# A change to a kernel

A Trainium2 kernel in raw Bass. Each change is traced through the code before it is run; then its result is given, and at the end why.

## The inputs

From the reference program:

~~~python
kernel_name = 'mk_adaln_d2_jaxref_r4_f7faf7'
~~~

The reference program's inputs, by name, type and shape:

~~~text
L0_attn_x: float32 [8, 512, 256]
L0_attn_Wqkv: float32 [768, 256]
L0_attn_Wproj: float32 [256, 256]
L0_attn_bproj: float32 [256]
L0_ffn_centroids: float32 [8, 256]
L0_ffn_ln_g: float32 [8, 256]
L0_ffn_ln_b: float32 [8, 256]
L0_ffn_w1: float32 [8, 1024, 256]
L0_ffn_b1: float32 [8, 1024]
L0_ffn_w2: float32 [8, 256, 1024]
L0_ffn_b2: float32 [8, 256]
L0_c: float32 [8, 256]
L0_wmod: float32 [256, 1536]
L1_attn_Wq: float32 [256, 256]
L1_attn_Wk: float32 [256, 256]
L1_attn_Wv: float32 [256, 256]
L1_attn_Wfc: float32 [256, 256]
L1_ffn_Wg: float32 [256, 8]
L1_ffn_W1: float32 [8, 256, 512]
L1_ffn_W2: float32 [8, 512, 256]
L1_c: float32 [8, 256]
L1_wmod: float32 [256, 1536]
~~~

## The kernel

This version passes the check below. Parts that the changes do not touch are left out, as marked.

~~~python
from contextlib import ExitStack
import numpy as np
import concourse.bass as bass
from concourse import mybir
ALU = mybir.AluOpType
ACT = mybir.ActivationFunctionType
AX = mybir.AxisListType
F32 = mybir.dt.float32
I32 = mybir.dt.int32
U32 = mybir.dt.uint32
P = 128
B, S, D = 8, 512, 256
T = B * S
NT = T // P
TB = S // P
C = D // P
H, HD = 16, 16
E = 8
F0, F1 = 1024, 512
NTILE = NT + E - 1
# ... lines 21 to 28 left out
    before = (p[:, None] < p[None, :])
# ... lines 30 to 39 left out
def two_layer_kernel(nc, a, dbg=None):
    ctx = ExitStack()
    with ctx:
        def sbuf(name, cols, dt=F32):
            return ctx.enter_context(nc.sbuf_tensor(name, [P, cols], dt))
        def sem(name):
            return ctx.enter_context(nc.semaphore(name))
        x = sbuf("x", NT * D)
        rows = sbuf("rows", NT * D)
        wlo = sbuf("wlo", 16384)
        whi = sbuf("whi", 16384)
# ... lines 51 to 53 left out
        slot_i = sbuf("slot_i", NT, I32)
        weight = sbuf("weight", NT)
# ... lines 56 to 60 left out
        small = sbuf("small", 96)
# ... lines 62 to 64 left out
        idx = [sbuf(f"idx{i}", 1, I32) for i in range(2)]
        psall = ctx.enter_context(nc.psum_tensor("psall", [P, 8 * 512], F32))
        ps = [psall[:, i * 512:(i + 1) * 512] for i in range(8)]
        x3 = x[:, :].rearrange("p (t d) -> p t d", d=D)
# ... lines 69 to 72 left out
        ident, before, ones, blocks = (cst[:, i * P:(i + 1) * P] for i in range(4))
# ... lines 74 to 85 left out
        slots_in = nc.dram_tensor("slots_in", [NTILE * P, D], F32).ap()
        slots_out = nc.dram_tensor("slots_out", [NTILE * P, D], F32).ap()
        s_x, s_cst, s_w1, s_w2, s_wa, s_modbc = (sem(n) for n in ("s_x", "s_cst", "s_w1", "s_w2", "s_wa", "s_modbc"))
        s_zero, s_scat, s_l1w, s_bias = (sem(n) for n in ("s_zero", "s_scat", "s_l1w", "s_bias"))
        class Chain:
            def __init__(self, eng, name):
                self.eng, self.sem, self.base, self.n, self.off = eng, sem(name), 0, 0, 0
            def put(self, ins):
                ins.then_inc(self.sem, 1)
                self.n += 1
                return ins
            def sync(self):
                self.eng.wait_ge(self.sem, self.off + (self.base + self.n))
            def do(self, ins):
                self.put(ins)
                self.sync()
            def loop(self, i, per):
                self.base, self.n, self.off, self.per = self.base + self.n, 0, i * per, per
            def end(self, times):
                assert self.n == self.per, f"marks in the body: {self.n}, not {self.per}"
                self.base, self.n, self.off = self.base + self.n * times, 0, 0
        def settle(eng):
            eng.nop(nofuse=True)
        def bc_mid(ap, n):
            return ap.unsqueeze(1).broadcast_to([ap.shape[0], n, ap.shape[1]])
        def bc_last(ap, n):
            return ap.unsqueeze(2).broadcast_to([ap.shape[0], ap.shape[1], n])
        cv = Carve(whi)
        wmod = cv(2 * C * 6 * D).rearrange("p (l c n) -> p l c n", l=2, c=C)
        cT = cv(2 * C * B)
        sgm = cv(2 * C * B)
# ... lines 117 to 123 stand in the diff
            @block.sync
            def _(eng):
                eng.dma_start(cT, a["cT"]).then_inc(s_c, 16)
# ... lines 127 to 139 stand in the diff
                eng.activation(sgm, cT, ACT.Exp, scale=-1.0).then_inc(s_e, 1)
            @block.vector
            def _(eng):
                ch = Chain(eng, "s_v0")
                eng.memset(zeros, 0.0).then_inc(s_z, 1)
# ... lines 145 to 147 left out
                ch.do(eng.tensor_scalar(sgm, sgm, 1.0, None, ALU.add))
                ch.do(eng.reciprocal(sgm, sgm))
                eng.tensor_tensor(cT, cT, sgm, ALU.mult).then_inc(s_sc, 1)
                eng.wait_ge(s_mm, 1)
                for n in range(6):
                    ch.put(eng.tensor_copy(mr[0:B, n * 512:(n + 1) * 512], ps[n][0:B, :]))
                ch.put(eng.tensor_copy(modT[:, :], ps[6][:, 0:2 * 12 * B]))
                ch.sync()
                for part in (CA, CB):
                    ch.put(eng.tensor_scalar(mr3[0:B, :, part, :], mr3[0:B, :, part, :], 1.0, None, ALU.add))
                    ch.put(eng.tensor_scalar(modT4[:, :, 2 * part:2 * part + 2, :],
                                             modT4[:, :, 2 * part:2 * part + 2, :], 1.0, None, ALU.add))
                ga3, gs3 = (g[0:B, :].rearrange("p (l d) -> p l d", l=2) for g in (g_abs, g_sgn))
# ... lines 161 to 166 left out
                eng.memset(small[:, 0:1], 0.0).then_inc(s_mr, 1)
            @block.tensor
            def _(eng):
                eng.wait_ge(s_sc, 1)
                c4 = cT.rearrange("p (l c b) -> p l c b", l=2, c=C)
                for l in range(2):
                    for n in range(3):
                        for c in range(C):
                            eng.matmul(ps[3 * l + n][0:B, :], c4[:, l, c, :], wmod[:, l, c, n * 512:(n + 1) * 512],
                                       start=c == 0, stop=c == C - 1)
                    for j in range(12):
                        for c in range(C):
                            last = eng.matmul(ps[6][:, (l * 12 + j) * B:(l * 12 + j + 1) * B],
                                              wmod[:, l, c, j * P:(j + 1) * P], c4[:, l, c, :],
                                              start=c == 0, stop=c == C - 1)
                last.then_inc(s_mm, 1)
        cv = Carve(whi)
# ... lines 184 to 206 left out
        def load_modbc(eng, parts):
            for n, (l, j) in enumerate(parts):
                eng.dma_start(modbc[:, :, n, :],
                              mod_rows4[:, l, j, :].unsqueeze(0).broadcast_to([P, B, D])).then_inc(s_modbc, 16)
        names = "mv1 rs1 n nT hT q eq phiq kv ek phik kvo kvm att o oT oTc pr pa mv2 rs2 h mv3 rs3 n2 hTT hTc aff key gh gx"
        ev = {n: sem("a_" + n) for n in names.split()}
        def run(eng, stages, ch=None, per=0):
            def step(s):
                for lag, stage in stages:
                    if not isinstance(s, int) or 0 <= s - lag < B:
                        stage(s - lag)
            step(0)
            step(1)
            with eng.Fori(2, B) as s:
                if ch:
                    ch.loop(s - 2, per)
                step(s)
                if ch:
                    ch.end(B - 2)
            step(B)
            step(B + 1)
        def wait_prev(eng, s, b, per=1):
            if not (isinstance(b, int) and b == 0):
                eng.wait_ge(s, b * per)
        with nc.Block() as block:
            @block.sync
            def _(eng):
                eng.dma_start(wqkv, a["wqkv0"]).then_inc(s_wa, 16)
                eng.dma_start(wproj, a["wproj0"]).then_inc(s_wa, 16)
# ... lines 236 to 241 stand in the diff
            def _(eng):
                ch = Chain(eng, "s_va")
                eng.wait_ge(s_x, 16)
                eng.wait_ge(s_cst, 16)
                def xk(b):
                    return [x3[:, bass.ds(b * TB + k, 1), :].rearrange("p o d -> p (o d)") for k in range(TB)]
                def mb(b, j):
                    return modbc[:, bass.ds(b, 1), j, :].broadcast_to([P, TB, D])
                def then(b, name, ins):
                    ins.then_inc(ev[name], 1)
                    eng.wait_ge(ev[name], b + 1)
                def moments(b, which, tiles):
                    st_, mv_, _ = stat_sets[which - 1]
                    settle(eng)
                    for k, ap in enumerate(tiles):
                        last = eng.bn_stats(st_[:, 6 * k:6 * k + 6], ap)
                    ch.do(last)
                    settle(eng)
                    for k in range(TB):
                        last = eng.bn_aggr(mv_[:, 2 * k:2 * k + 2], st_[:, 6 * k:6 * k + 6])
                    last.then_inc(ev[f"mv{which}"], 1)
                def normalize(b, which, outs, ins):
# ... lines 264 to 271 left out
                def norm_x(b):
                    wait_prev(eng, ev["nT"], b)
                    normalize(b, 1, [n3[:, k, :] for k in range(TB)], xk(b)).then_inc(ev["n"], 1)
# ... lines 275 to 280 left out
                def phi_k(b, tiles):
                    for k in tiles:
                        eng.wait_ge(ev["ek"], b * TB + (k + 1))
                        ch.do(eng.tensor_scalar(fk3[:, k, :], fk3[:, k, :], 1.0, None, ALU.min))
                        eng.scalar_tensor_tensor(fk3[:, k, :], ps[k % 2][:, 0:D], 0.0, fk3[:, k, :], ALU.max, ALU.add).then_inc(ev["phik"], 1)
                def mask_kv(b):
                    eng.wait_ge(ev["kvo"], b + 1)
                    wait_prev(eng, ev["att"], b)
                    for c in range(C):
                        eng.tensor_tensor(kvm[c][:, 0:P], ps[2 + c][:, 0:P], blocks, ALU.mult)
                        last = eng.tensor_scalar(kvm[c][:, P:PW], head_of, ps[2 + c][:, P:P + 1], None, ALU.mult)
                    last.then_inc(ev["kvm"], 1)
                def divide(b):
# ... lines 294 to 296 left out
                    out = fk.rearrange("p (k c h d) -> p c k h d", k=TB, c=C, d=HD)
                    for c in range(C):
                        last = eng.tensor_scalar(dens[:, c], att[:, c, :, P:PW], ATT_EPS, None, ALU.add)
                    ch.do(last)
                    ch.do(eng.reciprocal(den_sb, den_sb))
                    for c in range(C):
                        last = eng.tensor_tensor(out[:, c], att[:, c, :, 0:P].rearrange("p k (h d) -> p k h d", d=HD),
                                                 dens[:, c].unsqueeze(3).broadcast_to([P, TB, PH, HD]), ALU.mult)
# ... lines 305 to 310 stand in the diff
                    ch.do(eng.tensor_tensor(h3, h3, mb(b, 0), ALU.mult))
                    xb = x3[:, bass.ds(b * TB, TB), :]
                    ch.do(eng.tensor_tensor(xb, xb, h3, ALU.add))
                def stats_sum(b):
                    moments(b, 2, xk(b))
                def norm_h(b):
                    _, mv_, rs_ = stat_sets[1]
                    c1, s1 = (modbc[:, bass.ds(b, 1), j, :].rearrange("p o d -> p (o d)") for j in (1, 2))
                    eng.wait_ge(ev["rs2"], b + 1)
                    for k, xt in enumerate(xk(b)):
                        last = eng.scalar_tensor_tensor(h3[:, k, :], xt, mv_[:, 2 * k:2 * k + 1], c1, ALU.subtract, ALU.mult)
                    ch.do(last)
                    for k in range(TB):
                        last = eng.scalar_tensor_tensor(h3[:, k, :], h3[:, k, :], rs_[:, k:k + 1], s1, ALU.mult, ALU.add)
                    then(b, "h", last)
                    moments(b, 3, [h3[:, k, :] for k in range(TB)])
                def norm_rows(b):
                    normalize(b, 3, [rows3[:, bass.ds(b * TB + k, 1), :].rearrange("p o d -> p (o d)") for k in range(TB)],
                              [h3[:, k, :] for k in range(TB)]).then_inc(ev["n2"], 1)
                def keep_scores(b):
# ... lines 331 to 338 stand in the diff
            @block.gpsimd
            def _(eng):
                eng.wait_ge(s_modbc, 64)
                def add_h(b):
                    eng.wait_ge(ev["n2"], b + 1)
                    eng.wait_ge(ev["hTT"], b + 1)
                    eng.tensor_tensor(h3, h3, modbc[:, bass.ds(b, 1), 3, :].broadcast_to([P, TB, D]), ALU.mult).then_inc(ev["gh"], 1)
                    eng.wait_ge(ev["gh"], b + 1)
                    xb = x3[:, bass.ds(b * TB, TB), :]
                    eng.tensor_tensor(xb, xb, h3, ALU.add).then_inc(ev["gx"], 1)
                run(eng, [(2, add_h)])
            @block.scalar
            def _(eng):
                eng.preload_act_table_set("natural_log_exp_and_others")
                s_ln = [sem(f"a_ln{i}") for i in range(3)]
                def rstd_of(which):
                    _, mv_, rs_ = stat_sets[which - 1]
                    def stage(b):
                        eng.wait_ge(ev[f"mv{which}"], b + 1)
                        var = mv_.rearrange("p (k s) -> p k s", s=2)[:, :, 1]
                        eng.activation(rs_, var, ACT.Ln, bias=eps_t[:, :]).then_inc(s_ln[which - 1], 1)
                        eng.wait_ge(s_ln[which - 1], b + 1)
                        eng.activation(rs_, rs_, ACT.Exp, scale=-0.5).then_inc(ev[f"rs{which}"], 1)
# ... lines 362 to 376 left out
                def keep_kv(tiles):
                    def stage(b):
                        for k in tiles:
                            eng.wait_ge(ev["kv"], b * TB + (k + 1))
                            if k == 0:
                                wait_prev(eng, ev["kvo"], b)
                                wait_prev(eng, ev["oT"], b)
                            eng.activation(vs4[:, k, :, 0:P], ps[k % 2][:, D:2 * D].rearrange("p (c n) -> p c n", c=C), ACT.Copy)
                            eng.activation(fk3[:, k, :], ps[k % 2][:, 0:D], ACT.Exp).then_inc(ev["ek"], 1)
# ... lines 386 to 400 left out
            def _(eng):
                eng.wait_ge(s_cst, 16)
                eng.wait_ge(s_wa, 64)
# ... lines 404 to 412 left out
                def turn(src, at, ready, done, freed):
                    def stage(b):
                        eng.wait_ge(ev[ready], b + 1)
                        freed(b)
                        for k in range(TB):
                            for c in range(C):
                                last = eng.transpose(ps[at + c][:, k * P:(k + 1) * P], src[:, k, c * P:(c + 1) * P], ident)
                        last.then_inc(ev[done], 1)
# ... lines 421 to 461 left out
        cv = Carve(whi)
        onehot, eqx, rank, tt, incl, tmp = (cv(NT * E) for _ in range(6))
        gtx, thr_b, sel = (cv(NT * E) for _ in range(3))
        mx, amin, anyt = cv(NT), cv(NT), cv(NT)
# ... lines 466 to 482 left out
        def choose(eng, ch):
# ... lines 484 to 486 left out
            ch.do(eng.tensor_reduce(amin, te(eqx), AX.X, ALU.min))
            return eng.tensor_tensor(te(onehot), bc_mid(iota_e, NT), bc_last(amin, E), ALU.is_equal)
        def place(eng, ch):
            prefix_dve(eng, ch)
            total = incl.rearrange("p (e t) -> p e t", e=E)[:, :, NT - 1]
            ch.do(eng.tensor_scalar(cnt_i, total, float(P - 1), None, ALU.add))
            ch.do(eng.tensor_scalar(cnt_i, cnt_i, 7, None, ALU.arith_shift_right))
            ch.do(eng.tensor_copy(tiles_f, cnt_i))
            ch.do(eng.tensor_tensor_scan(tiles_incl, ones[:, 0:E], tiles_f, 0.0, ALU.mult, ALU.add))
            ch.do(eng.tensor_tensor(tiles_f, tiles_incl, tiles_f, ALU.subtract))
            ch.do(eng.tensor_scalar(tiles_f, tiles_f, float(P), None, ALU.mult))
            ch.do(eng.tensor_tensor(te(rank), te(rank), bc_mid(tiles_f, NT), ALU.add))
            ch.do(eng.tensor_tensor(rank, rank, onehot, ALU.mult))
            ch.do(eng.tensor_reduce(amin, te(rank), AX.X, ALU.add))
            ch.put(eng.tensor_copy(slot_i[:, :], amin))
            ch.do(eng.tensor_tensor(te(cmp), bc_last(tile_no, E), bc_mid(tiles_incl, NTILE + 1), ALU.is_ge))
            ch.do(eng.tensor_reduce(texp_f, te(cmp), AX.X, ALU.add))
            ch.put(eng.tensor_scalar(tile_expert[:, :], texp_f, float(E - 1), None, ALU.min))
            ch.sync()
        def scatter_rows(eng, first):
            for t in range(NT):
                eng.indirect_dma_start(slots_in, bass.IndirectOffsetOnAxis(slot_i[:, t:t + 1].bitcast(U32), 0), rows3[:, t, :], None,
# ... lines 509 to 515 stand in the diff
                choose(eng, ch).then_inc(p_one, 1)
                eng.wait_ge(p_pre, 1)
                place(eng, ch)
                eng.memset(small[:, 0:1], 0.0).then_inc(p_plan, 1)
                eng.wait_ge(p_exp, 1)
                ch.do(eng.tensor_scalar(weight[:, :], weight[:, :], 1.0, None, ALU.add))
                ch.do(eng.reciprocal(weight[:, :], weight[:, :]))
            @block.scalar
            def _(eng):
                eng.wait_ge(p_one, 1)
                eng.activation(weight[:, :], mx, ACT.Exp, scale=-1.0).then_inc(p_exp, 1)
            @block.tensor
            def _(eng):
                eng.wait_ge(p_one, 1)
                prefix_pe(eng, onehot).then_inc(p_pre, 1)
            @block.gpsimd
            def _(eng):
                eng.wait_ge(p_plan, 1)
                scatter_rows(eng, 0)
        class Tile:
            def __init__(self, i, at):
                self.j, self.par, self.pairs = i * 2 + at, at % 2, i + at // 2
# ... lines 538 to 540 left out
        def pipeline(eng, stages, head, count=NTILE):
# ... lines 542 to 553 left out
        def expert_stage(tag, cv, w_up, w_down, nf, prep_in, hidden_act, finish, waits):
# ... lines 555 to 560 left out
            e_ = {n: sem(f"{tag}_{n}") for n in "tin inT up hid tr act dn out".split()}
            s_in = [sem(f"{tag}_in{i}") for i in range(2)]
            s_st = [sem(f"{tag}_st{i}") for i in range(2)]
# ... lines 564 to 566 left out
            head = 6
            def expert_of(eng, t):
                return eng.value_load(tile_expert[0:1, bass.ds(t.j, 1)], min_val=0, max_val=E - 1)
            with nc.Block() as block:
                @block.sync
                def _(eng):
                    waits(eng, "sync")
                    def load(t):
                        if t.after(2):
                            eng.wait_ge(e_["tin"], t.j - 1)
                        eng.dma_start(xin[t.par], in_d[bass.ds(t.j, 1)].rearrange("o p d -> p (o d)")).then_inc(s_in[t.par], 16)
                    pipeline(eng, [(0, load)], head)
                @block.gpsimd
                def _(eng):
                    def store(t):
                        eng.wait_ge(e_["out"], t.j + 1)
                        eng.dma_start(out_d[bass.ds(t.j, 1)].rearrange("o p d -> p (o d)"), fout[t.par]).then_inc(s_st[t.par], 16)
                    pipeline(eng, [(3, store)], head)
                    for par in range(2):
                        eng.wait_ge(s_st[par], 16 * ((NTILE + 1 - par) // 2))
# ... lines 587 to 626 left out
                def _(eng):
                    waits(eng, "scalar")
                    def act_in(t):
                        e = expert_of(eng, t)
                        eng.wait_ge(e_["tin"], t.j + 1)
                        if t.after(2):
                            eng.wait_ge(e_["up"], t.j - 1)
                        settle(eng)
                        prep_in(eng, e, inT[t.par], b_in).then_inc(e_["inT"], 1)
                    def act_hidden(t):
                        e = expert_of(eng, t)
                        eng.wait_ge(e_["tr"], t.j + 1)
                        if t.after(2):
                            eng.wait_ge(e_["dn"], t.j - 1)
                        settle(eng)
                        hidden_act(eng, e, hidT[t.par], b_tr).then_inc(e_["act"], 1)
                    pipeline(eng, [(0, act_in), (2, act_hidden)], head)
                @block.vector
                def _(eng):
                    waits(eng, "vector")
                    def copy_hidden(t):
                        eng.wait_ge(e_["up"], t.j + 1)
                        if t.after(2):
                            eng.wait_ge(e_["tr"], t.j - 1)
                        for n in range(nbank):
                            last = eng.tensor_copy(hid[t.par][:, n * 512:(n + 1) * 512], b_up[n][:, :])
                        last.then_inc(e_["hid"], 1)
                    def out_rows(t):
                        e = expert_of(eng, t)
                        eng.wait_ge(e_["dn"], t.j + 1)
                        if t.after(2):
                            eng.wait_ge(s_st[t.par], t.pairs * 16)
                        finish(eng, e, fout[t.par], b_dn[t.par]).then_inc(e_["out"], 1)
                    pipeline(eng, [(1, copy_hidden), (3, out_rows)], head)
        cv = Carve(rows)
        g0T = cv(C * E).rearrange("p (c e) -> p c e", c=C)
        be0T = cv(C * E).rearrange("p (c e) -> p c e", c=C)
        b1T = cv(F0 // P * E).rearrange("p (f e) -> p f e", e=E)
# ... lines 665 to 671 stand in the diff
                eng.dma_start(b2bc, a["b2"].unsqueeze(0).broadcast_to([P, E, D])).then_inc(s_bias, 16)
            else:
# ... lines 674 to 680 stand in the diff
                                      scale=g0T[:, c, bass.ds(e, 1)], bias=be0T[:, c, bass.ds(e, 1)])
            return last
        def relu0(eng, e, dst, banks):
            for f in range(F0 // P):
                last = eng.activation(dst[:, f * P:(f + 1) * P], banks[f // 4][:, (f % 4) * P:(f % 4 + 1) * P], ACT.Relu,
                                      bias=b1T[:, f, bass.ds(e, 1)])
            return last
        def finish0(eng, e, dst, bank):
            return eng.tensor_tensor(dst, bank[:, 0:D], b2bc[:, bass.ds(e, 1), :].rearrange("p o d -> p (o d)"), ALU.add)
        expert_stage("f0", cv, wlo[:, :].rearrange("p (e c n) -> p e c n", e=E, c=C),
                     whi[:, :].rearrange("p (e f n) -> p e f n", e=E, n=D), F0 // P, prep0, relu0, finish0, waits0)
        GR = P // 8
        cv = Carve(whi)
        modbc = cv(B * 4 * D).rearrange("p (b j d) -> p b j d", b=B, d=D)
# ... lines 695 to 701 left out
        cw = Carve(wlo)
        qk16 = [cw(4 * 8 * P).rearrange("p (n t) -> p n t", n=4 * 8) for _ in range(2)]
        qg = [cw(H * P).rearrange("p (t h) -> p t h", t=P) for _ in range(2)]
        h1s, h1T, tmp1, tmp2 = cw(D), cw(D), cw(D), cw(D)
        vp = [cw(GR * (HD + 1)).rearrange("p (g n) -> p g n", g=GR) for _ in range(2)]
        sc = [cw(GR * 32).rearrange("p (g n) -> p g n", n=32) for _ in range(2)]
        fin = [vs[:, 0:D], vs[:, D:2 * D]]
        vrow, orow = vs[:, 2 * D:3 * D], vs[:, 3 * D:4 * D]
        oc = extra[:, 0:D].rearrange("p (g d) -> p g d", g=GR)
        ln1, ln2 = ([(small[:, o:o + 6], small[:, o + 6:o + 8], small[:, o + 8:o + 9]) for o in at] for at in ((0, 9), (18, 27)))
        mx1, rs1 = small[:, 64:80], small[:, 80:96]
        b_s = psall[:, 0:4 * 512].rearrange("p (g n) -> p g n", g=GR)
        b_qk, b_turn, b_o, b_v = ps[4], ps[5], ps[6], ps[7]
        b_pv = b_o[:, 0:GR * (HD + 1)].rearrange("p (g n) -> p g n", g=GR)
# ... lines 716 to 718 left out
        v_d = nc.dram_tensor("v_turn", [NT, P, D], F32).ap()
        o_d = [nc.dram_tensor(f"o_turn{i}", [P, D], F32).ap() for i in range(2)]
        class Token:
            def __init__(self, i, at):
                self.t, self.par, self.pairs, self.b = i * 4 + at, at % 2, i * 2 + at // 2, i + at // 4
                self.static = isinstance(i, int)
            def after(self, n):
                return not self.static or self.t >= n
            def wait(self, eng, s, ahead):
# ... lines 728 to 747 stand in the diff
        s_gat = [sem(f"s_gat{i}") for i in range(2)]
        s_qst, s_qld, s_vld, s_ost, s_old = (sem(n) for n in ("s_qst", "s_qld", "s_vld", "s_ost", "s_old"))
        s_vone, s_ebz = sem("s_vone"), sem("s_ebz")
        with nc.Block() as block:
            @block.sync
            def _(eng):
                eng.dma_start(wqkv1, a["wqkv1"]).then_inc(s_wa, 16)
                eng.dma_start(wfc, a["wfc"]).then_inc(s_wa, 16)
                eng.dma_start(wg, a["wg"]).then_inc(s_wa, 16)
                eng.dma_start(mask, a["mask"]).then_inc(s_wa, 16)
                load_modbc(eng, [(0, GB), (1, GA), (1, CB), (1, SB_)])
                def store_qkv(t):
                    eng.wait_ge(c_["qke"], t.t + 1)
                    eng.dma_start(qk_d[t.par].rearrange("(c p) t -> p c t", p=P), qkT.rearrange("p (c t) -> p c t", c=4)).then_inc(s_qst, 16)
                    settle(eng)
                    eng.dma_start(v_d[bass.ds(t.t, 1)].rearrange("o p d -> (o p) d"), vrow).then_inc(s_qst, 16)
                def load_qk(t):
                    eng.wait_ge(s_qst, t.t * 32 + 32)
                    settle(eng)
                    t.wait(eng, c_["ss"], -2)
                    eng.dma_start(qk16[t.par][0:HD], qk_d[t.par].rearrange("(n d) t -> d n t", d=HD)).then_inc(s_qld, 16)
# ... lines 769 to 776 left out
                def store_o(t):
                    eng.wait_ge(c_["oc"], t.t + 1)
                    eng.dma_start(o_d[t.par].rearrange("(g t) (h d) -> (t h) g d", g=GR, d=HD), oc).then_inc(s_ost, 16)
# ... lines 780 to 784 left out
                token_pipeline(eng, [(8, store_o), (8, load_o), (6, load_v), (2, store_qkv), (2, load_qk)])
            @block.gpsimd
            def _(eng):
                eng.memset(vp[0][:, :, HD:HD + 1], 1.0)
                eng.memset(vp[1][:, :, HD:HD + 1], 1.0).then_inc(s_vone, 1)
                eng.memset(ebd[0], 0.0)
                eng.memset(ebd[1], 0.0).then_inc(s_ebz, 1)
                eng.wait_ge(s_wa, 128)
                def gather(t):
                    if t.after(2):
                        eng.wait_ge(c_["f"], t.t - 1)
                    eng.tensor_copy(idx[t.par][:, :], slot_i[:, bass.ds(t.t, 1)]).then_inc(c_["gi"], 1)
                    eng.wait_ge(c_["gi"], t.t + 1)
                    settle(eng)
                    eng.indirect_dma_start(fin[t.par], None, slots_out, bass.IndirectOffsetOnAxis(idx[t.par][:, :].bitcast(U32), 0),
                                           bounds_check=NTILE * P - 1, oob_is_err=False).then_inc(s_gat[t.par], 16)
                def mask_scores(t):
                    eng.wait_ge(c_["comp"], t.t + 1)
                    s3 = sc[t.par]
                    eng.tensor_tensor(s3, s3, bc_mid(mask, GR), ALU.add).then_inc(c_["msk"], 1)
# ... lines 805 to 837 stand in the diff
                        eng.wait_ge(c_["nT"], t.t)
                    eng.tensor_scalar(n1, xt(t), ln1[t.par][1][:, 0:1], ln1[t.par][2], ALU.subtract, ALU.mult).then_inc(c_["n"], 1)
                def norm2(t):
                    eng.wait_ge(c_["rs2"], t.t + 1)
# ... lines 842 to 849 stand in the diff
                    settle(eng)
                    eng.tensor_copy(key3[:, bass.ds(t.t, 1), :].rearrange("p o e -> p (o e)"), b_lg).then_inc(c_["key"], 1)
# ... lines 852 to 858 stand in the diff
                    if t.after(2):
                        eng.wait_ge(c_["pv"], t.t - 1)
                    else:
                        eng.wait_ge(s_ebz, 1)
                    for q in range(4):
                        rows_q = slice(32 * q, 32 * q + 32)
                        last = eng.transpose(ebd[t.par][rows_q, :, 32 * q:32 * q + 32], sc[t.par][rows_q])
                    last.then_inc(c_["et"], 1)
                def divide(t):
# ... lines 868 to 877 stand in the diff
                eng.preload_act_table_set("natural_log_exp_and_others")
                def rstd_of(t, n, ln, mv_name, done):
                    eng.wait_ge(c_[mv_name], t.t + 1)
                    eng.activation(ln[2], ln[1][:, 1:2], ACT.Ln, bias=eps_t[:, :]).then_inc(s_l[n], 1)
                    eng.wait_ge(s_l[n], t.t + 1)
                    eng.activation(ln[2], ln[2], ACT.Exp, scale=-0.5).then_inc(c_[done], 1)
                def rstd1(t):
                    rstd_of(t, 0, ln1[t.par], "mv1", "rs1")
                def rstd2(t):
                    rstd_of(t, 1, ln2[t.par], "mv2", "rs2")
                def shift_h(t):
# ... lines 889 to 891 left out
                    settle(eng)
                    for c in range(C):
                        last = eng.activation(hTk[:, c * P:(c + 1) * P], b_turn[:, c * P:(c + 1) * P], ACT.Identity,
                                              scale=modT4[:, 1, 2 * CA + c, bass.ds(t.b, 1)], bias=modT4[:, 1, 2 * SA + c, bass.ds(t.b, 1)])
# ... lines 896 to 908 left out
                def order_q(t):
                    eng.wait_ge(s_qld, t.t * 16 + 16)
                    t.wait(eng, c_["ss"], -2)
                    eng.activation(qg[t.par][0:HD], qk16[t.par][0:HD, 0:H, :].rearrange("p h t -> p t h"), ACT.Copy).then_inc(c_["qo"], 1)
# ... lines 913 to 918 left out
                def keep_h(t):
                    eng.wait_ge(c_["h"], t.t + 1)
                    settle(eng)
                    eng.activation(rows3[:, bass.ds(t.t, 1), :].rearrange("p o d -> p (o d)"), h1s, ACT.Copy).then_inc(c_["h1r"], 1)
# ... lines 923 to 926 left out
                def exps(t):
                    eng.wait_ge(c_["sub"], t.t + 1)
                    eng.activation(sc[t.par], sc[t.par], ACT.Exp, scale=HD ** -0.5).then_inc(c_["ex"], 1)
# ... lines 930 to 932 left out
            def _(eng):
                eng.wait_ge(s_wa, 128)
# ... lines 935 to 996 left out
        q_sub, q_exp, q_part, q_cnt, q_gt, q_ng, q_eq, q_pe, q_one, q_pre, q_plan = (
            sem("q_" + n) for n in "sub exp part cnt gt ng eq pe one pre plan".split())
        thr_f, cand_f = thr.bitcast(F32), cand.bitcast(F32)
        with nc.Block() as block:
            @block.sync
            def _(eng):
                eng.dma_start(wlo[:, 0:8192], a["W1"]).then_inc(s_l1w, 16)
                eng.dma_start(wlo[:, 8192:16384], a["W2"]).then_inc(s_l1w, 16)
            @block.vector
            def _(eng):
                ch = Chain(eng, "s_vq")
                ch.do(eng.tensor_reduce(mx, key3, AX.X, ALU.max))
                eng.tensor_tensor(key3, key3, bc_last(mx, E), ALU.subtract).then_inc(q_sub, 1)
# ... lines 1010 to 1016 left out
                with eng.Fori(0, PROB_BITS) as i:
# ... lines 1018 to 1020 left out
                    eng.tensor_reduce(part, te(tmp).rearrange("p t e -> p e t"), AX.X, ALU.add).then_inc(q_part, 1)
# ... lines 1022 to 1028 left out
                eng.tensor_reduce(part, te(gtx).rearrange("p t e -> p e t"), AX.X, ALU.add).then_inc(q_gt, 1)
                eng.tensor_tensor(te(sel), key3, bc_mid(thr_f, NT), ALU.is_equal).then_inc(q_eq, 1)
# ... lines 1031 to 1048 left out
                eng.memset(small[:, 0:1], 0.0).then_inc(q_plan, 1)
            @block.scalar
            def _(eng):
                eng.wait_ge(q_sub, 1)
                eng.activation(key[:, :], key[:, :], ACT.Exp).then_inc(q_exp, 1)
            @block.tensor
            def _(eng):
                with eng.Fori(0, PROB_BITS) as i:
                    eng.wait_ge(q_part, i + 1)
                    eng.matmul(ps[0][:, 0:E], ones, part, start=True, stop=True).then_inc(q_cnt, 1)
                eng.wait_ge(q_gt, 1)
                eng.matmul(ps[2][:, 0:E], ones, part, start=True, stop=True)
                eng.wait_ge(q_eq, 1)
                prefix_pe(eng, sel).then_inc(q_pe, 1)
                eng.wait_ge(q_one, 1)
                prefix_pe(eng, onehot).then_inc(q_pre, 1)
            @block.gpsimd
            def _(eng):
                eng.wait_ge(q_plan, 1)
                scatter_rows(eng, NT)
# ... lines 1069 to 1072 left out
            return eng.activation(dst, bank[:, 0:D], ACT.Copy)
        def gelu1(eng, e, dst, banks):
            return eng.activation(dst, banks[0][:, :], ACT.Gelu)
        def finish1(eng, e, dst, bank):
            return eng.tensor_copy(dst, bank[:, 0:D])
        expert_stage("f1", Carve(rows), wlo[:, 0:8192].rearrange("p (e c n) -> p e c n", e=E, c=C),
# ... lines 1079 to 1122 stand in the diff
    import concourse.bacc as bacc
    from concourse.bass_utils import run_bass_kernel_spmd
    def k_major(w):
        w = np.asarray(w)
        w = w.reshape(*w.shape[:-2], w.shape[-2] // P, P, w.shape[-1])
        return np.ascontiguousarray(np.moveaxis(w, -2, 0))
    def turned(w):
        return np.swapaxes(np.asarray(w), -1, -2)
    arrays = {
# ... lines 1132 to 1138 left out
        "w1": k_major(turned(L0_ffn_w1)).reshape(P, -1),
        "b1T": k_major(turned(L0_ffn_b1)),
        "w2": k_major(turned(L0_ffn_w2)).reshape(P, -1),
        "b2": np.asarray(L0_ffn_b2),
# ... lines 1143 to 1162 left out
~~~

## The check

Each version is built for the chip and then run in the instruction-level simulator with its race detector on. The run must end, and the outputs must be finite and agree with the reference within bounds. A version can fail by a data race, a semaphore race, a deadlock, NaN or inf, wrong values, a read of memory that it has not written, or a refusal by the build. The simulator fills memory that was never written with NaN and refuses most reads of bytes that still belong to an earlier tile.

## Change 1, to the kernel above

~~~diff
--- before.py
+++ after.py
@@ -117,7 +117,7 @@
         mr = cv(2 * 6 * D)
         g_abs = cv(2 * D)
         g_sgn = cv(2 * D)
-        zeros = cv(D)
+        zeros = wlo[:, 0:D]
         mr3 = mr.rearrange("p (l j d) -> p l j d", l=2, d=D)
         s_c, s_e, s_sc, s_mm, s_mr, s_md, s_z = (sem(n) for n in ("s_c", "s_e", "s_sc", "s_mm", "s_mr", "s_md", "s_z"))
         with nc.Block() as block:
@@ -127,13 +127,9 @@
                 eng.dma_start(wmod, a["wmod"]).then_inc(s_c, 16)
                 eng.dma_start(cst[:, :], a["consts"]).then_inc(s_cst, 16)
                 eng.dma_start(x3, a["x"].rearrange("(t p) d -> p t d", p=P)).then_inc(s_x, 16)
-                eng.wait_ge(s_z, 1)
-                eng.dma_start(slots_in.rearrange("(j p) d -> p j d", p=P), bc_mid(zeros, NTILE)).then_inc(s_zero, 16)
-                eng.dma_start(wlo[:, :], a["w1"]).then_inc(s_w1, 16)
                 eng.wait_ge(s_mr, 1)
                 eng.dma_start(mod_d, mr[0:B, :]).then_inc(s_md, 16)
                 eng.wait_ge(s_md, 16)
-                eng.wait_ge(s_zero, 16)
             @block.scalar
             def _(eng):
                 eng.wait_ge(s_c, 32)
@@ -236,6 +232,10 @@
                 eng.dma_start(cent, a["cent"]).then_inc(s_wa, 16)
                 eng.dma_start(bproj, a["bproj"].partition_broadcast(P)).then_inc(s_wa, 16)
                 load_modbc(eng, [(0, GA), (0, CB), (0, SB_), (0, GB)])
+                eng.wait_ge(s_z, 1)
+                eng.dma_start(slots_in.rearrange("(j p) d -> p j d", p=P), bc_mid(zeros, NTILE)).then_inc(s_zero, 16)
+                eng.wait_ge(s_zero, 16)
+                eng.dma_start(wlo[:, :], a["w1"]).then_inc(s_w1, 16)
                 eng.wait_ge(s_wa, 64)
                 eng.wait_ge(s_modbc, 64)
             @block.vector
@@ -305,6 +305,8 @@
                     last.then_inc(ev["o"], 1)
                 def add_attention(b):
                     eng.wait_ge(ev["pr"], b + 1)
+                    eng.wait_ge(s_wa, 64)
+                    eng.wait_ge(s_modbc, 64)
                     wait_prev(eng, ev["gx"], b)
                     wait_prev(eng, ev["hTT"], b)
                     then(b, "pa", eng.tensor_tensor(h3, b_pr.rearrange("p (k d) -> p k d", d=D), bc_mid(bproj, TB), ALU.add))
@@ -331,8 +333,6 @@
                     eng.wait_ge(ev["aff"], b + 1)
                     settle(eng)
                     eng.tensor_copy(key3[:, bass.ds(b * TB, TB), :].rearrange("p k e -> p (k e)"), ps[4][:, 0:TB * E]).then_inc(ev["key"], 1)
-                eng.wait_ge(s_wa, 64)
-                eng.wait_ge(s_modbc, 64)
                 run(eng, [(2, divide), (1, phi_q), (2, add_attention), (1, lambda b: phi_k(b, (0, 1))), (2, stats_sum),
                           (1, lambda b: phi_k(b, (2, 3))), (0, stats_x), (2, norm_h), (1, mask_kv), (0, norm_x),
                           (2, norm_rows), (2, keep_scores)], ch, 13)
@@ -509,7 +509,15 @@
                                        bounds_check=NTILE * P - 1, oob_is_err=False).then_inc(s_scat, 16)
             eng.wait_ge(s_scat, 16 * (first + NT))
         p_one, p_pre, p_mx, p_exp, p_plan = (sem(n) for n in ("p_one", "p_pre", "p_mx", "p_exp", "p_plan"))
+        plan_cols = 4096
+        assert cv.at <= plan_cols
         with nc.Block() as block:
+            @block.sync
+            def _(eng):
+                eng.dma_start(whi[:, plan_cols:], a["w2"][:, plan_cols:]).then_inc(s_w2, 16)
+                eng.wait_ge(p_plan, 1)
+                eng.wait_ge(p_exp, 1)
+                eng.dma_start(whi[:, 0:plan_cols], a["w2"][:, 0:plan_cols]).then_inc(s_w2, 16)
             @block.vector
             def _(eng):
                 ch = Chain(eng, "s_vp")
@@ -665,7 +673,6 @@
         b2bc = cv(E * D).rearrange("p (e d) -> p e d", e=E)
         def waits0(eng, who):
             if who == "sync":
-                eng.dma_start(whi[:, :], a["w2"]).then_inc(s_w2, 16)
                 eng.dma_start(g0T, a["ln_gT"]).then_inc(s_bias, 16)
                 eng.dma_start(be0T, a["ln_bT"]).then_inc(s_bias, 16)
                 eng.dma_start(b1T, a["b1T"]).then_inc(s_bias, 16)
@@ -674,7 +681,7 @@
                 eng.wait_ge(s_bias, 64)
                 if who == "tensor":
                     eng.wait_ge(s_w1, 16)
-                    eng.wait_ge(s_w2, 16)
+                    eng.wait_ge(s_w2, 32)
         def prep0(eng, e, dst, bank):
             for c in range(C):
                 last = eng.activation(dst[:, c * P:(c + 1) * P], bank[:, c * P:(c + 1) * P], ACT.Identity,
@@ -728,20 +735,22 @@
                 if self.after(-ahead):
                     count = self.t + (ahead + 1)
                     eng.wait_ge(s, min(count, NT) if self.static else count)
-        def token_pipeline(eng, stages):
+        def token_pipeline(eng, stages, ch=None, per=0):
             head = 12
             def step(i, at):
-                for lags, stage in stages:
-                    tokens = [Token(i, at - lag) if not isinstance(i, int) or 0 <= at - lag < NT else None for lag in lags]
-                    if any(tokens):
-                        stage(*tokens)
-            stages = [(lags if isinstance(lags, tuple) else (lags,), stage) for lags, stage in stages]
+                for lag, stage in stages:
+                    if not isinstance(i, int) or 0 <= at - lag < NT:
+                        stage(Token(i, at - lag))
             for at in range(head):
                 step(0, at)
             with eng.Fori(0, (NT - head) // 4) as i:
+                if ch:
+                    ch.loop(i, 4 * per)
                 for k in range(4):
                     step(i, head + k)
-            for at in range(NT, NT + max(max(lags) for lags, _ in stages)):
+                if ch:
+                    ch.end((NT - head) // 4)
+            for at in range(NT, NT + max(lag for lag, _ in stages)):
                 step(0, at)
         names = "f mv1 rs1 n nT hT qkv qke qo ss comp msk sub ex et pv oc tO oT pr pa mv2 rs2 h h1r tH h1T lg key gi"
         c_ = {n: sem("c_" + n) for n in names.split()}
@@ -805,33 +814,29 @@
                 token_pipeline(eng, [(5, mask_scores), (0, gather)])
             @block.vector
             def _(eng):
-                ch = {}
+                ch = Chain(eng, "s_vc")
                 eng.wait_ge(s_modbc, 128)
-                s_d = {n: sem("cd_" + n) for n in "t1 x1 b1 t2 x2 b2 n2a n2b mx rc".split()}
-                def then(t, name, ins):
-                    ins.then_inc(s_d[name], 1)
-                    eng.wait_ge(s_d[name], t.t + 1)
                 def xt(t):
                     return x3[:, bass.ds(t.t, 1), :].rearrange("p o d -> p (o d)")
                 def mb(t, j):
                     return modbc[:, bass.ds(t.b, 1), j, :].rearrange("p o d -> p (o d)")
-                def moments(t, ln, names, done):
-                    settle(eng)
-                    then(t, names, eng.bn_stats(ln[0], xt(t)))
+                def moments(t, ln, done):
+                    settle(eng)
+                    ch.do(eng.bn_stats(ln[0], xt(t)))
                     settle(eng)
                     eng.bn_aggr(ln[1], ln[0]).then_inc(c_[done], 1)
                 def add_experts(t):
                     eng.wait_ge(s_gat[t.par], t.pairs * 16 + 16)
-                    then(t, "t1", eng.scalar_tensor_tensor(tmp1, fin[t.par], weight[:, bass.ds(t.t, 1)], mb(t, 0), ALU.mult, ALU.mult))
+                    ch.do(eng.scalar_tensor_tensor(tmp1, fin[t.par], weight[:, bass.ds(t.t, 1)], mb(t, 0), ALU.mult, ALU.mult))
                     eng.tensor_tensor(xt(t), xt(t), tmp1, ALU.add).then_inc(c_["f"], 1)
                     eng.wait_ge(c_["f"], t.t + 1)
-                    moments(t, ln1[t.par], "b1", "mv1")
+                    moments(t, ln1[t.par], "mv1")
                 def add_attention(t):
                     eng.wait_ge(c_["pr"], t.t + 1)
                     eng.tensor_tensor(tmp2, b_pr, mb(t, 1), ALU.mult).then_inc(c_["pa"], 1)
                     eng.wait_ge(c_["pa"], t.t + 1)
-                    then(t, "x2", eng.tensor_tensor(xt(t), xt(t), tmp2, ALU.add))
-                    moments(t, ln2[t.par], "b2", "mv2")
+                    ch.do(eng.tensor_tensor(xt(t), xt(t), tmp2, ALU.add))
+                    moments(t, ln2[t.par], "mv2")
                 def norm1(t):
                     eng.wait_ge(c_["rs1"], t.t + 1)
                     if t.after(1):
@@ -842,8 +847,8 @@
                     if t.after(1):
                         eng.wait_ge(c_["h1r"], t.t)
                         eng.wait_ge(c_["tH"], t.t)
-                    then(t, "n2a", eng.tensor_scalar(h1s, xt(t), ln2[t.par][1][:, 0:1], ln2[t.par][2], ALU.subtract, ALU.mult))
-                    then(t, "n2b", eng.tensor_tensor(h1s, h1s, mb(t, 2), ALU.mult))
+                    ch.do(eng.tensor_scalar(h1s, xt(t), ln2[t.par][1][:, 0:1], ln2[t.par][2], ALU.subtract, ALU.mult))
+                    ch.do(eng.tensor_tensor(h1s, h1s, mb(t, 2), ALU.mult))
                     eng.tensor_tensor(h1s, h1s, mb(t, 3), ALU.add).then_inc(c_["h"], 1)
                 def keep_logits(t):
                     eng.wait_ge(c_["lg"], t.t + 1)
@@ -852,7 +857,7 @@
                 def sub_max(t):
                     s3 = sc[t.par]
                     eng.wait_ge(c_["msk"], t.t + 1)
-                    then(t, "mx", eng.tensor_reduce(mx1, s3, AX.X, ALU.max))
+                    ch.do(eng.tensor_reduce(mx1, s3, AX.X, ALU.max))
                     eng.tensor_tensor(s3, s3, bc_last(mx1, 32), ALU.subtract).then_inc(c_["sub"], 1)
                 def turn_exp(t):
                     eng.wait_ge(c_["ex"], t.t + 1)
@@ -868,10 +873,10 @@
                     eng.wait_ge(c_["pv"], t.t + 1)
                     if t.after(1):
                         eng.wait_ge(s_ost, t.t * 16)
-                    then(t, "rc", eng.reciprocal(rs1, b_pv[:, :, HD]))
+                    ch.do(eng.reciprocal(rs1, b_pv[:, :, HD]))
                     eng.tensor_tensor(oc, b_pv[:, :, 0:HD], bc_last(rs1, HD), ALU.mult).then_inc(c_["oc"], 1)
                 token_pipeline(eng, [(2, norm1), (11, norm2), (8, divide), (10, add_attention), (6, turn_exp),
-                                     (11, keep_logits), (5, sub_max), (1, add_experts)])
+                                     (11, keep_logits), (5, sub_max), (1, add_experts)], ch, 8)
             @block.scalar
             def _(eng):
                 s_l = [sem("ca_l1"), sem("ca_l2")]
@@ -1079,44 +1084,46 @@
                      wlo[:, 8192:16384].rearrange("p (e f n) -> p e f n", e=E, n=D), F1 // P, prep1, gelu1, finish1, waits1)
         cv = Carve(whi)
         gb1 = cv(B * D).rearrange("p (b d) -> p b d", b=B)
-        fr = [cv(D) for _ in range(TB)]
+        NG = 2 * TB
+        fr = [cv(D) for _ in range(NG)]
+        idx_f = cv(NG, I32)
         z_gb, z_gi, z_f, z_out = (sem("z_" + n) for n in "gb gi f out".split())
-        z_gat = [sem(f"z_gat{k}") for k in range(TB)]
+        z_gat = [sem(f"z_gat{k}") for k in range(NG)]
         with nc.Block() as block:
             @block.sync
             def _(eng):
                 eng.dma_start(gb1, mod_rows4[:, 1, GB, :].unsqueeze(0).broadcast_to([P, B, D])).then_inc(z_gb, 16)
                 out_b = a["out"].rearrange("(b k p) d -> b p k d", k=TB, p=P)
                 with eng.Fori(0, B) as b:
-                    eng.wait_ge(z_f, b * TB + (TB + 1))
+                    eng.wait_ge(z_f, b * TB + (TB + NG))
                     eng.dma_start(out_b[bass.ds(b, 1)].rearrange("o p k d -> p (o k) d"), x3[:, bass.ds(b * TB, TB), :]).then_inc(z_out, 16)
                 eng.wait_ge(z_out, 16 * B)
             @block.gpsimd
             def _(eng):
-                with eng.Fori(0, B) as b:
-                    for k in range(TB):
-                        eng.wait_ge(z_f, b * TB + 1)
-                        eng.tensor_copy(idx[k % 2][:, :], slot_i[:, bass.ds(b * TB + k, 1)]).then_inc(z_gi, 1)
-                        eng.wait_ge(z_gi, b * TB + (k + 1))
+                with eng.Fori(0, NT // NG) as i:
+                    for k in range(NG):
+                        eng.wait_ge(z_f, i * NG + (k + 1))
+                        eng.tensor_copy(idx_f[:, k:k + 1], slot_i[:, bass.ds(i * NG + k, 1)]).then_inc(z_gi, 1)
+                        eng.wait_ge(z_gi, i * NG + (k + 1))
                         settle(eng)
-                        eng.indirect_dma_start(fr[k], None, slots_out, bass.IndirectOffsetOnAxis(idx[k % 2][:, :].bitcast(U32), 0),
+                        eng.indirect_dma_start(fr[k], None, slots_out, bass.IndirectOffsetOnAxis(idx_f[:, k:k + 1].bitcast(U32), 0),
                                                bounds_check=NTILE * P - 1, oob_is_err=False).then_inc(z_gat[k], 16)
-                        if k >= 1:
-                            eng.wait_ge(z_gat[k - 1], b * 16 + 16)
             @block.vector
             def _(eng):
                 ch = Chain(eng, "s_vz")
-                eng.memset(small[:, 0:1], 0.0).then_inc(z_f, 1)
+                eng.memset(small[:, 0:1], 0.0).then_inc(z_f, NG)
                 eng.wait_ge(z_gb, 16)
-                with eng.Fori(0, B) as b:
-                    ch.loop(b, TB)
-                    for k in range(TB):
-                        xk = x3[:, bass.ds(b * TB + k, 1), :].rearrange("p o d -> p (o d)")
-                        eng.wait_ge(z_gat[k], b * 16 + 16)
-                        ch.do(eng.scalar_tensor_tensor(fr[k], fr[k], weight[:, bass.ds(b * TB + k, 1)],
-                                                       gb1[:, bass.ds(b, 1), :].rearrange("p o d -> p (o d)"), ALU.mult, ALU.mult))
+                with eng.Fori(0, NT // NG) as i:
+                    ch.loop(i, NG)
+                    for k in range(NG):
+                        t = i * NG + k
+                        xk = x3[:, bass.ds(t, 1), :].rearrange("p o d -> p (o d)")
+                        eng.wait_ge(z_gat[k], i * 16 + 16)
+                        ch.do(eng.scalar_tensor_tensor(fr[k], fr[k], weight[:, bass.ds(t, 1)],
+                                                       gb1[:, bass.ds(i * (NG // TB) + k // TB, 1), :].rearrange("p o d -> p (o d)"),
+                                                       ALU.mult, ALU.mult))
                         eng.tensor_tensor(xk, xk, fr[k], ALU.add).then_inc(z_f, 1)
-                    ch.end(B)
+                    ch.end(NT // NG)
 def kernel(L0_attn_x, L0_attn_Wqkv, L0_attn_Wproj, L0_attn_bproj, L0_ffn_centroids, L0_ffn_ln_g, L0_ffn_ln_b,
            L0_ffn_w1, L0_ffn_b1, L0_ffn_w2, L0_ffn_b2, L0_c, L0_wmod, L1_attn_Wq, L1_attn_Wk, L1_attn_Wv,
            L1_attn_Wfc, L1_ffn_Wg, L1_ffn_W1, L1_ffn_W2, L1_c, L1_wmod):
~~~

### Trace

1. Hunks in order.
 - `zeros` moves from the whi carve to `wlo[:, 0:D]`.
 - The slots_in zero fill, the w1 load and the s_zero wait leave block 1 and appear in the attention block's sync queue, after `load_modbc`.
 - Vector's waits on s_wa and s_modbc move from before `run` into `add_attention`.
 - The plan block gains a sync queue that loads w2 in two pieces (columns 4096 up, then 0 to 4096), with an assert on `cv.at`. `waits0` loses its w2 load, and tensor waits s_w2 at 32.
 - `token_pipeline` drops tuple lags and takes `ch, per`.
 - The token block's vector queue replaces ten "cd_" semaphores with Chain "s_vc", per 8.
 - The final block goes from 4 to NG = 8 buffers, with `idx_f`, eight z_gat semaphores, and z_f seeded by NG.

2. zeros in wlo. The writer is `eng.memset(zeros, 0.0).then_inc(s_z, 1)` in block 1. The reader is the DMA behind `eng.wait_ge(s_z, 1)` in the attention block. Could w1 overwrite the zeros while the fill reads them? `eng.wait_ge(s_zero, 16)` stands between the two DMAs, and the Trainium skill says that a DMA's full count of 16 means all its data has landed, so the source has been read. Could attention tensors live in wlo? In the passing version w1 was already arriving there during attention, and nothing before f0 reads w1, so the region carried only w1.

3. Who needed the removed s_zero wait? The scatter into slots_in does. It runs on gpsimd in the plan block. Sync passes s_zero inside the attention block, so the fill is complete before that block ends. Tensor in f0 still has `eng.wait_ge(s_w1, 16)` for w1.

4. Vector's moved waits. The first `modbc` or `bproj` use must follow them. The stage list has divide, phi_q, add_attention, then stats_sum, norm_h and norm_rows. Steps 0 and 1 run only lags 0 and 1; lag 2 first runs at s = 2 with b = 0. In that step `divide` touches att, dens and fk. `add_attention` then waits 64 and 64 before its `bc_mid(bproj, TB)` and `mb(b, 0)`. norm_h reads modbc parts 1 and 2 later in the same queue. Four s_wa loads (wqkv, wproj, cent, bproj) give 64, and four modbc loads give 64, so each wait needs every load. The printed earlier stages use x3, PSUM, blocks and head_of; s_x and s_cst cover those that came by DMA. Waits add no Chain marks, so 13 stands.

5. Plan block, high piece. `whi[:, plan_cols:]` is written at block start. Plan tensors end at `cv.at`, asserted to be at most 4096. The printed ones are nine of 256 and three of 32, 2400 columns, plus left-out ones. Could an attention read of whi still be running? The printed attention chains mostly end in waits across engines, but gpsimd's final `gx` add for b = 7, for one, has no printed waiter. Whether h3 lies in whi is left out. The version depends on the block end joining the engines there, as the plan's own writes to whi's low columns also do.

6. Low piece, columns 0 to 4096. Readers are vector, scalar (`mx`) and tensor (`onehot`). Tensor's p_pre is awaited by vector before `place`; `place` ends in `ch.sync()` before the memset that raises p_plan. Scalar's read of mx ends at p_exp. Sync waits both. After p_plan, vector touches only `weight`, and gpsimd reads slot_i and rows, which are separate tensors. So nothing reads the overwritten columns late. Two DMAs make 32, and `wait_ge(s_w2, 32)` requires both. a["w2"] is [128, 8·8·256 = 16384], so the slices match.

7. token_pipeline. Every printed caller passes plain integer lags and single-token stages; scalar's and tensor's lists are left out. Loop trips: (32 − 12)/4 = 5. With the greatest lag 11, at = 12 gives token 1, and the last trip reaches at = 31; the tail runs to at = 42.

8. Is per = 8 right? Marks per step: norm2 2, divide 1, add_attention 1 plus bn_stats 1, sub_max 1, add_experts 1 plus bn_stats 1. That sums to 8; norm1, turn_exp and keep_logits have none. Four steps give 32 = 4·per, so the assert in `end` holds. If the prologue left N marks, the first body mark waits N + 1, trip 2 starts at N + 64 + 1, and after the loop base is N + 160. All increments come from vector, and each `do` waits for its own before the next, so no other increment can meet a wait.

9. Dependences under the Chain. tmp1 is read by the add that c_["f"] closes; bn_stats is awaited before bn_aggr; h1s steps are each awaited; mx1 and rs1 are awaited before their readers. These are the waits the old per-name semaphores made.

10. Final block, credits. z_f starts at 8. Gather t = 8i + k waits 8i + k + 1 = t + 1, so for t = 8 it waits 9: token 0 consumed, fr[0] free. Trip 0 waits 1 to 8, all met by the memset. Trip 2, k = 3 waits 20, meaning tokens 0 to 11 are done; t = 19 reuses the buffer of t = 11. Last: t = 31 waits 32. Sync's b = 0 waits 12, tokens 0 to 3; b = 7 waits 40 = 8 + 32, the total.

11. Could idx_f[k] be rewritten while its gather reads it? The z_f wait precedes the copy, and vector raised z_f only after `eng.wait_ge(z_gat[k], i * 16 + 16)`. That also leaves one DMA in flight per z_gat[k], so the removed `z_gat[k - 1]` wait guarded nothing still needed. The copy is closed by z_gi at 8i + k + 1.

12. Indices: `i * (NG // TB) + k // TB` is 2i + k//4; for t = 19 it is 4, which equals 19 // 4. Chain has 8 marks per trip and four trips. Carve use is 2048 + 2048 + 8 of 16384 columns.

13. Is `then_inc(z_f, NG)` on a memset legal? The Trainium skill lists compute semaphores as incrementing by 1. Every other printed compute increment is 1, so this is an untested form. No printed line shows the builder refusing it, and its arithmetic is sound. The Carve forms `cv.at` and `cv(NG, I32)` rest on left-out lines; `thr.bitcast(F32)` suggests that integer carving exists. Semaphore count falls: ten go, while one Chain and four z_gat arrive.

14. Weighing: no ordering or counting fault is found. The riskiest new access is the low w2 piece over the plan scratch, closed by `eng.wait_ge(p_plan, 1)` and `eng.wait_ge(p_exp, 1)`. The remaining doubts are the increment of 8 and the left-out attention tail. The forecast is that it passes.

Verdict before the run: it passes the check (chance of passing: 83 in 100).

### Result

The version passed the check.

## Why change 1 passed

A near version failed with a data race:

~~~text
RaceCondition: Single-core race (core 0)
WRITE(whi) without proper synchronization with prior op READ(whi) which is Activation instruction #178, but this WRITE is only synchronized with Activation instructions through #177. The current op is SDMA packets on HWDGE queue of SP (qSPDynamicHW) engines 0,1,2,3,4,5,6,7,8,9,10,11,12,13,14,15 (#16 on engine 0).
Prior Instruction I-1228 : ACT Activation wait:S[p_one]>=1 out=[dt.float32@weight_set:[[32, 128], [1, 32]]] in=[dt.float32@whi_set+2304:[[16384, 128], [1, 32]], 0, -1, 0] func=ActivationFunctionType.Exp  update:S[p_exp]++1
[cut]
~~~

From that version to this one:

~~~diff
--- before.py
+++ after.py
@@ -517,4 +517,5 @@
                 eng.dma_start(whi[:, plan_cols:], a["w2"][:, plan_cols:]).then_inc(s_w2, 16)
                 eng.wait_ge(p_plan, 1)
+                eng.wait_ge(p_exp, 1)
                 eng.dma_start(whi[:, 0:plan_cols], a["w2"][:, 0:plan_cols]).then_inc(s_w2, 16)
             @block.vector
~~~

The place that could break most easily is the second w2 piece, `whi[:, 0:plan_cols]`, which overwrites the plan's scratch while the plan block is still running. One reader there is ScalarE: `eng.activation(weight[:, :], mx, ACT.Exp, scale=-1.0).then_inc(p_exp, 1)`.

Vector raises p_plan before it reaches its own `eng.wait_ge(p_exp, 1)`. So p_plan covers vector's reads, and through p_pre the TensorE pass over `onehot`, but says nothing about ScalarE. The Trainium skill states that engines run in parallel and synchronize only through semaphores.

The near version lacked only sync's `eng.wait_ge(p_exp, 1)`. Its message names an SDMA write to whi on SP's queue against Activation instruction #178, ordered only through #177. That read is at `whi_set+2304`, 32 columns. Nine carved tensors of NT * E = 256 columns put `mx` at exactly 2304, and the instruction waits on p_one and updates p_exp.

With the line present, sync issues the low piece only after that activation has completed. The high piece needs no such wait: `assert cv.at <= plan_cols` keeps the plan's scratch below column 4096. The w2 load formerly stood in `waits0`, after the plan block.

The trace in hindsight. The forecast was right. Step 6 decided it: it listed vector, TensorE and ScalarE as readers of the low columns and closed ScalarE's read of `mx` with p_exp, the very wait whose absence the near run punished. Step 14 also named this access as the riskiest.

Step 11 is false in "vector raised z_f only after": `eng.memset(small[:, 0:1], 0.0).then_inc(z_f, NG)` raises it by 8 with no z_gat wait. Its conclusion stands, because those 8 credits cover only the first trip and every later rewrite needs an increment that follows the z_gat wait.

The result settles step 13's doubt about an increment of 8 for the build and simulator; on a chip it is not run. Step 5 rested on left-out lines for the attention tail, and step 13 for the carve forms.

To carry over. When a load into reused scratch moves up into the block that still reads that scratch, list every engine that reads it and check that the load waits on a semaphore covering each one; a "plan done" signal from one engine does not cover another engine whose result it has not yet awaited.
